# Double-buffered loading of the first head's weights in the attention phase, with semaphore bookkeeping in the tokeniser and router

A Trainium2 kernel in raw Bass, reviewed for correctness before it was run.

## The reference

~~~python
import numpy as np
import jax
import jax.numpy as jnp
def _softmax(x, axis=-1):
    return jax.nn.softmax(x, axis=axis)
def _gelu(x):
    return jax.nn.gelu(x, approximate=True)
def _silu(x):
    return jax.nn.silu(x)
def _sigmoid(x):
    return jax.nn.sigmoid(x)
def _layernorm(x, axis=-1, eps=1e-05):
    m = jnp.mean(x, axis=axis, keepdims=True)
    v = jnp.var(x, axis=axis, keepdims=True)
    return (x - m) / jnp.sqrt(v + eps)
def _scatter_add(tgt, idx, src, axis=0):
    return tgt.at[idx].add(src)
def _segment_sum(src, seg, n):
    return jax.ops.segment_sum(src, seg, n)
kernel_name = 'mk_audio_tower_d1_tok_audfeat2048_r4_b63ad5'
def setup_inputs(seed: int=0):
    np.random.seed(seed)
    _w = jnp.asarray
    def _rec_inputs():
        import jax
        import jax.numpy as jnp
        _rk = jax.random.key(seed)
        x = -0.000392918 + 0.999932 * jax.random.normal(jax.random.fold_in(_rk, 1), (128, 375, 64), jnp.float32)
        return x
    x = _rec_inputs()
    def _L0_tok_setup():
        import jax, jax.numpy as jnp
        import numpy as np
        TIN = 16
        FEAT = 64
        IN_DIM = TIN * FEAT
        HDIM = 512
        EPS = 1e-06
        def layer_norm(x, gamma, beta, eps):
            mu = jnp.mean(x, axis=-1, keepdims=True)
            var = jnp.mean(jnp.square(x - mu), axis=-1, keepdims=True)
            return (x - mu) * jax.lax.rsqrt(var + eps) * gamma + beta
        key = jax.random.key(seed)
        ks = jax.random.split(key, 4)
        x = jax.random.normal(ks[0], (64, 1024, FEAT), dtype=jnp.float32)
        W = jax.random.normal(ks[1], (IN_DIM, HDIM), dtype=jnp.float32) / np.sqrt(IN_DIM)
        b = jnp.zeros((HDIM,), dtype=jnp.float32)
        g1 = jnp.ones((IN_DIM,), dtype=jnp.float32)
        b1 = jnp.zeros((IN_DIM,), dtype=jnp.float32)
        g2 = jnp.ones((HDIM,), dtype=jnp.float32)
        b2 = jnp.zeros((HDIM,), dtype=jnp.float32)
        return {'x': x, 'W': W, 'b': b, 'g1': g1, 'b1': b1, 'g2': g2, 'b2': b2}
    _L0_tok_all = _L0_tok_setup()
    _L0_tok_in = {k: v for k, v in _L0_tok_all.items() if k in ('W', 'b', 'g1', 'b1', 'g2', 'b2')}
    del _L0_tok_all
    def _L0_attn_setup():
        import jax, jax.numpy as jnp
        import numpy as np
        EPS = 1e-06
        N_REP = 4
        def _qk_norm(a):
            a32 = a.astype(jnp.float32)
            var = jnp.mean(jnp.square(a32), axis=-1, keepdims=True)
            return (a32 * jax.lax.rsqrt(var + EPS)).astype(a.dtype)
        key = jax.random.key(seed)
        ks = jax.random.split(key, 5)
        B, Tq, C, H, D, Hkv = (2, 512, 512, 16, 128, 4)
        s = 0.02
        return {'x_q': jax.random.normal(ks[0], (B, Tq, C), dtype=jnp.float32), 'Wq': jax.random.normal(ks[1], (C, H, D), dtype=jnp.float32) * s, 'Wk': jax.random.normal(ks[2], (C, Hkv, D), dtype=jnp.float32) * s, 'Wv': jax.random.normal(ks[3], (C, Hkv, D), dtype=jnp.float32) * s, 'Wo': jax.random.normal(ks[4], (H * D, C), dtype=jnp.float32) * s}
    _L0_attn_all = _L0_attn_setup()
    _L0_attn_in = {k: v for k, v in _L0_attn_all.items() if k in ('Wq', 'Wk', 'Wv', 'Wo')}
    del _L0_attn_all
    def _L0_ffn_setup():
        import jax, jax.numpy as jnp
        import numpy as np
        BS, SLEN, DIM, HID, E, TOPK = (4, 512, 512, 448, 8, 2)
        key = jax.random.key(seed)
        ks = jax.random.split(key, 9)
        s = 0.02
        return {'x': jax.random.normal(ks[0], (BS, SLEN, DIM), jnp.float32), 'gate_w': jax.random.normal(ks[1], (DIM, E), jnp.float32) * s, 'w1': jax.random.normal(ks[2], (E, DIM, HID), jnp.float32) * s, 'w2': jax.random.normal(ks[3], (E, HID, DIM), jnp.float32) * s, 'w3': jax.random.normal(ks[4], (E, DIM, HID), jnp.float32) * s, 'sw1': jax.random.normal(ks[5], (DIM, HID), jnp.float32) * s, 'sw2': jax.random.normal(ks[6], (HID, DIM), jnp.float32) * s, 'sw3': jax.random.normal(ks[7], (DIM, HID), jnp.float32) * s, 'expert_bias': jnp.zeros((E,), jnp.float32)}
    _L0_ffn_all = _L0_ffn_setup()
    _L0_ffn_in = {k: v for k, v in _L0_ffn_all.items() if k in ('gate_w', 'w1', 'w2', 'w3', 'sw1', 'sw2', 'sw3', 'expert_bias')}
    del _L0_ffn_all
    return {'x': x, 'L0_tok_W': _L0_tok_in['W'], 'L0_tok_b': _L0_tok_in['b'], 'L0_tok_g1': _L0_tok_in['g1'], 'L0_tok_b1': _L0_tok_in['b1'], 'L0_tok_g2': _L0_tok_in['g2'], 'L0_tok_b2': _L0_tok_in['b2'], 'L0_attn_Wq': _L0_attn_in['Wq'], 'L0_attn_Wk': _L0_attn_in['Wk'], 'L0_attn_Wv': _L0_attn_in['Wv'], 'L0_attn_Wo': _L0_attn_in['Wo'], 'L0_ffn_gate_w': _L0_ffn_in['gate_w'], 'L0_ffn_w1': _L0_ffn_in['w1'], 'L0_ffn_w2': _L0_ffn_in['w2'], 'L0_ffn_w3': _L0_ffn_in['w3'], 'L0_ffn_sw1': _L0_ffn_in['sw1'], 'L0_ffn_sw2': _L0_ffn_in['sw2'], 'L0_ffn_sw3': _L0_ffn_in['sw3'], 'L0_ffn_expert_bias': _L0_ffn_in['expert_bias']}
def reference(x, L0_tok_W, L0_tok_b, L0_tok_g1, L0_tok_b1, L0_tok_g2, L0_tok_b2, L0_attn_Wq, L0_attn_Wk, L0_attn_Wv, L0_attn_Wo, L0_ffn_gate_w, L0_ffn_w1, L0_ffn_w2, L0_ffn_w3, L0_ffn_sw1, L0_ffn_sw2, L0_ffn_sw3, L0_ffn_expert_bias):
    import jax
    import jax.numpy as jnp
    def _L0_tok_ref(x, W, b, g1, b1, g2, b2):
        import jax, jax.numpy as jnp
        import numpy as np
        TIN = 16
        FEAT = 64
        IN_DIM = TIN * FEAT
        HDIM = 512
        EPS = 1e-06
        def layer_norm(x, gamma, beta, eps):
            mu = jnp.mean(x, axis=-1, keepdims=True)
            var = jnp.mean(jnp.square(x - mu), axis=-1, keepdims=True)
            return (x - mu) * jax.lax.rsqrt(var + eps) * gamma + beta
        bsz, T, F = x.shape
        n_patch = T // TIN
        x = x[:, :n_patch * TIN, :].reshape(bsz, n_patch, TIN * F)
        x = layer_norm(x, g1, b1, EPS)
        x = jnp.einsum('bpd,dh->bph', x, W) + b
        return layer_norm(x, g2, b2, EPS)
    def _L0_attn_ref(x_q, Wq, Wk, Wv, Wo):
        import jax, jax.numpy as jnp
        import numpy as np
        EPS = 1e-06
        N_REP = 4
        def _qk_norm(a):
            a32 = a.astype(jnp.float32)
            var = jnp.mean(jnp.square(a32), axis=-1, keepdims=True)
            return (a32 * jax.lax.rsqrt(var + EPS)).astype(a.dtype)
        B, Tq, C = x_q.shape
        D = Wq.shape[-1]
        q = jnp.einsum('btc,chd->bthd', x_q, Wq)
        k = jnp.einsum('btc,chd->bthd', x_q, Wk)
        v = jnp.einsum('btc,chd->bthd', x_q, Wv)
        q = _qk_norm(q)
        k = _qk_norm(k)
        k = jnp.repeat(k, N_REP, axis=2)
        v = jnp.repeat(v, N_REP, axis=2)
        scale = jnp.asarray(1.0 / np.sqrt(D), dtype=q.dtype)
        logits = jnp.einsum('bqhd,bkhd->bhqk', q, k) * scale
        attn = jax.nn.softmax(logits, axis=-1)
        out = jnp.einsum('bhqk,bkhd->bqhd', attn, v)
        out = out.reshape(B, Tq, -1)
        return out @ Wo
    def _L0_ffn_ref(x, gate_w, w1, w2, w3, sw1, sw2, sw3, expert_bias):
        import jax, jax.numpy as jnp
        import numpy as np
        BS, SLEN, DIM, HID, E, TOPK = (4, 512, 512, 448, 8, 2)
        bs, slen, dim = x.shape
        T = bs * slen
        xf = x.reshape(T, dim)
        scores = jax.nn.softmax((xf @ gate_w).astype(jnp.float32), axis=-1)
        _, sel = jax.lax.top_k(scores + expert_bias[None, :], TOPK)
        top_scores = jnp.take_along_axis(scores, sel, axis=1)
        flat_sel = sel.reshape(-1)
        counts = jnp.bincount(flat_sel, length=E).astype(jnp.int32)
        order = jnp.argsort(flat_sel, stable=True)
        top_scores_sorted = top_scores.reshape(-1)[order]
        token_idx = order // TOPK
        routed_in = xf[token_idx] * top_scores_sorted[:, None]
        h = jax.nn.silu(jax.lax.ragged_dot(routed_in, w1, counts)) * jax.lax.ragged_dot(routed_in, w3, counts)
        routed_out = jax.lax.ragged_dot(h, w2, counts)
        out = jax.nn.silu(xf @ sw1) * (xf @ sw3) @ sw2
        out = out.at[token_idx].add(routed_out)
        return out.reshape(bs, slen, dim)
    h = _L0_tok_ref(x, L0_tok_W, L0_tok_b, L0_tok_g1, L0_tok_b1, L0_tok_g2, L0_tok_b2)
    h = h + _L0_attn_ref(_layernorm(h, axis=-1), L0_attn_Wq, L0_attn_Wk, L0_attn_Wv, L0_attn_Wo)
    h = h + _L0_ffn_ref(_layernorm(h, axis=-1), L0_ffn_gate_w, L0_ffn_w1, L0_ffn_w2, L0_ffn_w3, L0_ffn_sw1, L0_ffn_sw2, L0_ffn_sw3, L0_ffn_expert_bias)
    return h
_drawn_inputs = setup_inputs
def setup_inputs(seed=0):
    import zlib
    import numpy as np
    out = dict(_drawn_inputs(seed))
    spreads = {'L0_tok_b': (0.0, 0.1),
     'L0_tok_g1': (1.0, 0.2),
     'L0_tok_b1': (0.0, 0.1),
     'L0_tok_g2': (1.0, 0.2),
     'L0_tok_b2': (0.0, 0.1),
     'L0_ffn_expert_bias': (0.0, 0.8)}
    factors = {'L0_ffn_gate_w': 8.0,
     'L0_ffn_w1': 8.0,
     'L0_ffn_w2': 8.0,
     'L0_ffn_w3': 8.0,
     'L0_ffn_sw1': 8.0,
     'L0_ffn_sw2': 8.0,
     'L0_ffn_sw3': 8.0}
    for name, (base, spread) in spreads.items():
        noise = np.random.default_rng([zlib.crc32(name.encode()), seed]).standard_normal(out[name].shape)
        drawn = base * np.exp(spread * noise) if base else spread * noise
        out[name] = jnp.asarray(drawn.astype(out[name].dtype))
    for name, factor in factors.items():
        out[name] = (out[name] * factor).astype(out[name].dtype)
    return out
~~~

## The kernel before

This version passed the check below.

Parts that the change does not touch are left out, as marked.

~~~python
from contextlib import ExitStack
import numpy as np
import concourse.bass as bass
from concourse import mybir
ALU = mybir.AluOpType
ACT = mybir.ActivationFunctionType
AX = mybir.AxisListType
F32 = mybir.dt.float32
F32R = mybir.dt.float32r
U32 = mybir.dt.uint32
P = 128
BATCH, FRAMES, FEAT, TIN = 128, 375, 64, 16
NPATCH = FRAMES // TIN
IN_DIM = TIN * FEAT
DIM = 512
TOK = BATCH * NPATCH
WSEQ = 16
WT = WSEQ * NPATCH
WIN = TOK // WT
ROWS = [128, 128, WT - 256]
TPW = len(ROWS)
KC = DIM // P
XC = IN_DIM // P
EPS_TOK = 1e-6
EPS_LN = 1e-5
# ... lines 26 to 34 left out
TPU = 2 * TPW
UNITS = WIN // 2
# ... lines 37 to 59 left out
def tokenise(nc, x, W, b, g1, b1, g2, b2, ident, h_sb, normed_t):
    with ExitStack() as ctx:
        def sb(name, shape, dt=F32):
            return ctx.enter_context(nc.sbuf_tensor(name, shape, dt))
        def sem(name):
            return ctx.enter_context(nc.semaphore(name))
# ... lines 66 to 90 left out
        xt_ps = ctx.enter_context(nc.psum_tensor("xt_ps", [P, 4, KC, P], F32))
        acc = ctx.enter_context(nc.psum_tensor("acc", [P, 2, DIM], F32))
        ht_ps = ctx.enter_context(nc.psum_tensor("ht_ps", [P, 2, KC, P], F32))
        consts_in = sem("consts_in")
        w_in = [sem(f"w_in{c}") for c in range(XC)]
        x_in = [sem(f"x_in{j}") for j in range(TPW)]
        b1_spread = sem("b1_spread")
        w_hi_ready = sem("w_hi_ready")
        w_ready = sem("w_ready")
        bias_mm = sem("bias_mm")
        bias_ready = sem("bias_ready")
        consts_set = sem("consts_set")
        stats_done = [sem(f"stats_done{i}") for i in range(3)]
        mv_done = [sem(f"mv_done{i}") for i in range(3)]
        var_ready = [sem(f"var_ready{i}") for i in range(3)]
        shift_steps = [sem(f"shift_steps{i}") for i in range(3)]
        rstd_ready = [sem(f"rstd_ready{i}") for i in range(3)]
        xhat_ready = sem("xhat_ready")
        xt_done = sem("xt_done")
        xt_hi_done = sem("xt_hi_done")
        xt_lo_done = sem("xt_lo_done")
        acc_done = sem("acc_done")
        proj_ready = sem("proj_ready")
        centred = sem("centred")
        h_ready = sem("h_ready")
        norm3_ready = sem("norm3_ready")
        ht_done = sem("ht_done")
        ht_hi_done = sem("ht_hi_done")
# ... lines 119 to 124 left out
        def _(sp):
# ... lines 126 to 130 left out
            def load_weights():
                for c in range(XC):
                    sp.dma_start(w_raw[:, c, :], W[c * P:c * P + P, :]).then_inc(w_in[c], 16)
            def load(at):
                (u, i), j = at, at[1] % TPW
# ... lines 136 to 151 left out
        def _(pool):
# ... lines 153 to 158 left out
            pool.wait_ge(consts_in, 16 * 5)
            for c in range(XC):
                pool.tensor_scalar(b1_wide[:, c, :], zeros[:], b1_col[:, c:c + 1], None, ALU.add)\
                    .then_inc(b1_spread, 1)
            def power(n, at):
                i, R, N = at[1] % 3, rows_of(at[1]), number(at)
                col = slice(i, i + 1)
                pool.wait_ge(mv_done[n], N + 1)
                pool.tensor_tensor(ve[n][0:R, col], mv[n][0:R, i, 1:2], eps[0:R, n:n + 1], ALU.add)\
                    .then_inc(var_ready[n], 1)
                if n != 1:
                    pool.tensor_tensor(shift[n][0:R, col], mv[n][0:R, i, 0:1], minus_one[0:R, :], ALU.mult)\
                        .then_inc(shift_steps[n], 1)
                pool.wait_ge(var_ready[n], N + 1)
                power = pool.tensor_tensor(rstd[n][0:R, col], ve[n][0:R, col], minus_half[0:R, :], ALU.pow)
                if n == 1:
                    power.then_inc(rstd_ready[n], 1)
                    return
                power.then_inc(shift_steps[n], 1)
                pool.wait_ge(shift_steps[n], 2 * N + 2)
                pool.tensor_tensor(shift[n][0:R, col], shift[n][0:R, col], rstd[n][0:R, col], ALU.mult)\
                    .then_inc(rstd_ready[n], 1)
            def store(at):
                (u, i), j = at, at[1] % TPW
                pool.wait_ge(ht_lo_done, number(at) + 1)
                pool.dma_start(normed_t[u * 2 + i // TPW, :, :, :, 128 * j:128 * j + ROWS[j]],
                             ht[:, i % 3, :, :, 0:ROWS[j]].bitcast(F32)).then_inc(ht_stored[i % 3], 16)
            def step(u, i):
                for n, lag in enumerate((0, PROJ, LN2)):
                    if at := back(u, i, lag):
                        power(n, at)
                if at := back(u, i, HT):
# ... lines 191 to 193 left out
        def _(act):
            def weights_high():
                act.wait_ge(consts_in, 16 * 5)
                for c in range(XC):
                    act.wait_ge(w_in[c], 16)
                    act.activation(w_hi[:, c, :], w_raw[:, c, :], ACT.Identity, scale=g1_col[:, c:c + 1])\
                        .then_inc(w_hi_ready, 1)
# ... lines 201 to 213 left out
            def h_high(at):
                i, R = at[1], rows_of(at[1])
                act.wait_ge(ht_done, number(at) + 1)
                if not first(at, 3):
                    act.wait_ge(ht_stored[i % 3], 16 * (at[0] * 2 + i // 3))
                act.copy(ht[:, i % 3, 0, :, 0:R], ht_ps[:, i % 2, :, 0:R]).then_inc(ht_hi_done, 1)
            def step(u, i):
                if at := back(u, i, XHAT):
# ... lines 222 to 225 left out
                if at := back(u, i, LN3):
                    R = rows_of(at[1])
# ... lines 228 to 236 left out
        def _(pe):
            pe.wait_ge(b1_spread, XC)
            for c in range(XC):
                pe.wait_ge(w_in[c], 16)
                mm = pe.matmul(acc[:, 0, :], b1_wide[:, c, :], w_raw[:, c, :], start=c == 0, stop=c == XC - 1)
            mm.then_inc(bias_mm, 1)
# ... lines 243 to 286 left out
        def _(dve):
            def weights_low():
                for c in range(XC):
                    dve.wait_ge(w_hi_ready, c + 1)
                    dve.scalar_tensor_tensor(w_lo[:, c, :], w_raw[:, c, :], g1_col[:, c:c + 1],
                                             w_hi[:, c, :].bitcast(F32), ALU.mult, ALU.subtract).then_inc(w_ready, 1)
                dve.wait_ge(bias_mm, 1)
                dve.tensor_tensor(bias_row[:], acc[:, 0, :], bias_row[:], ALU.add).then_inc(bias_ready, 1)
# ... lines 295 to 306 left out
            def step(u, i):
# ... lines 308 to 333 left out
                if at := in2:
                    k, s, R = at[1] % 2, at[1] % 3, rows_of(at[1])
                    dve.wait_ge(rstd_ready[1], number(at) + 1)
                    dve.scalar_tensor_tensor(proj[0:R, k, :], proj[0:R, k, :], mv[1][0:R, s, 0:1], g2_row[0:R, :],
                                             ALU.subtract, ALU.mult).then_inc(centred, 1)
                if out3:
                    mean_and_variance(1, out3)
# ... lines 341 to 347 left out
                if at := back(u, i, HT):
                    k, R = at[1], rows_of(at[1])
                    dve.wait_ge(ht_hi_done, number(at) + 1)
                    dve.tensor_tensor(ht[:, k % 3, 1, :, 0:R], ht_ps[:, k % 2, :, 0:R],
                                      ht[:, k % 3, 0, :, 0:R].bitcast(F32), ALU.subtract).then_inc(ht_lo_done, 1)
                if in2:
                    mean_and_variance(2, in2)
            tile_steps(dve, HT, step)
HEADS, KV_HEADS, HD = 16, 4, 128
REP = HEADS // KV_HEADS
GSEQ = 4
GT = GSEQ * NPATCH
GPW = WSEQ // GSEQ
QW = REP * HD
WCOLS = QW + 2 * HD + DIM
WPART = WCOLS // 2
EPS_QK = 1e-6
MASKED = -16384.0
BF16 = mybir.dt.bfloat16
TURNS = KV_HEADS * WIN // 2
TURNS_HEAD = WIN // 2
def attend(nc, Wq, Wk, Wv, Wo, ident, h_sb, normed_t):
    with ExitStack() as ctx:
        def sb(name, shape, dt=F32):
            return ctx.enter_context(nc.sbuf_tensor(name, shape, dt))
        def sem(name):
            return ctx.enter_context(nc.semaphore(name))
# ... lines 375 to 392 left out
        o_t = sb("o_t", [P, 2, REP, WT], F32R)
        ident_b = sb("ident_b", [GT, GT], BF16)
        mask = sb("mask", [GT, REP, GT], BF16)
        ones = sb("ones", [GT, 2], F32R)
        rden_col = sb("rden_col", [GT, REP])
        kv_ps = ctx.enter_context(nc.psum_tensor("kv_ps", [P, GPW, 2 * HD], F32))
        proj_ps = ctx.enter_context(nc.psum_tensor("proj_ps", [P, 2, DIM], F32))
        turn_ps = ctx.enter_context(nc.psum_tensor("turn_ps", [P, 2, DIM], F32))
        o_ps = ctx.enter_context(nc.psum_tensor("o_ps", [P, DIM], F32))
        den_ps = ctx.enter_context(nc.psum_tensor("den_ps", [P, DIM], F32))
        consts = sem("aconsts")
        mask_steps = sem("mask_steps")
        w_in = sem("aw_in")
        w_hi_done = sem("aw_hi_done")
        w_lo_done = sem("aw_lo_done")
        hn_in = [sem(f"hn_in{i}") for i in range(2)]
        raw_done = sem("raw_done")
        squared = sem("squared")
        summed = sem("summed")
        var_ready = sem("avar_ready")
        rs_ready = sem("rs_ready")
        normalised = sem("normalised")
        turned = sem("turned")
        turned_hi = sem("turned_hi")
        turned_lo = sem("turned_lo")
# ... lines 418 to 421 left out
        p_hi_done = sem("p_hi_done")
        p_lo_done = sem("p_lo_done")
        pv_done = sem("pv_done")
        den_done = sem("den_done")
        rden_ready = sem("rden_ready")
        rden_spread = sem("rden_spread")
        rden_taken = sem("rden_taken")
        o_norm_ready = sem("o_norm_ready")
        o_hi_done = sem("o_hi_done")
        o_lo_done = sem("o_lo_done")
        out_done = sem("out_done")
        h_added = sem("h_added")
        K = 1
        TILE_AT = [0, None, 1, 2]
        def count(at):
            return at[0] * 2 + at[1]
        def first_step(at, n=1):
            return isinstance(at[0], int) and count(at) < n
        def steps(eng, step):
            def both(u, i):
                step(earlier(u, i, 0, TURNS, 2), earlier(u, i, 1, TURNS, 2))
            run_steps(eng, TURNS, 2, 1, both)
        def slot(at):
            return at[0] // TURNS_HEAD % 2
        def part_source(head, c, half):
            rows = bass.ds(c * P, P)
            if half == 0:
# ... lines 449 to 452 left out
        def next_part(at):
            u, i = at
            return (u // TURNS_HEAD + 1) % 2, u % TURNS_HEAD, slice(i * WPART, i * WPART + WPART)
        block = ctx.enter_context(nc.Block())
        @block.sync
        def _(sp):
            def load_hn(at):
                u, i = at
                if not first_step(at, 2):
                    sp.wait_ge(raw_done, 4 * (count(at) - 1))
                sp.dma_start(hn[:, i, :, :, :].bitcast(F32), normed_t[bass.ds((u % TURNS_HEAD) * 2 + i, 1)]
                             .rearrange("a p s c t -> (a p) s c t")).then_inc(hn_in[i], 16)
            def load_part(head, c, half):
                for col, src, n in part_source(head, c, half):
                    sp.dma_start(w_raw[:, col:col + n], src).then_inc(w_in, 16)
            load_hn((0, 0))
            for n in range(2 * KC):
                if n:
                    sp.wait_ge(w_lo_done, n)
                load_part(0, n // 2, n % 2)
            def step(front, rear):
                if front:
                    if not first_step(front):
                        load_hn(front)
                    u, i = front
                    sp.wait_ge(w_lo_done, 2 * KC + count(front))
                    load_part((u // TURNS_HEAD + 1) % KV_HEADS, u % TURNS_HEAD, i)
            steps(sp, step)
        @block.gpsimd
        def _(pool):
            pool.memset(minus_half[:], -0.5).then_inc(consts, 1)
            pool.memset(ones[:].bitcast(F32), 1.0).then_inc(consts, 1)
            pool.tensor_copy(ident_b[:], ident[0:GT, 0:GT]).then_inc(consts, 1)
            pool.memset(mask[:], 0.0).then_inc(mask_steps, 1)
            for j in range(GSEQ):
                part = mask[:, :, j * NPATCH:j * NPATCH + NPATCH]
                for side, (base, sign) in enumerate(((-j * NPATCH, 1), (j * NPATCH + NPATCH - 1, -1))):
                    pool.wait_ge(mask_steps, 1 + 2 * j + side)
# ... lines 491 to 493 left out
            pool.wait_ge(consts, 3)
            def step(front, rear):
                if front:
                    for s in range(4):
                        R = GT if s == K else ROWS[TILE_AT[s]]
                        pool.wait_ge(var_ready, 4 * count(front) + s + 1)
                        pool.tensor_tensor(rs[0:R, s, :], var[0:R, s, :], minus_half[0:R, :], ALU.pow)\
                            .then_inc(rs_ready, 1)
            steps(pool, step)
        @block.scalar
        def _(act):
            for n in range(2 * KC):
                act.wait_ge(w_in, 32 * (n + 1))
                act.copy(w_hi[:, 0, n // 2, n % 2 * WPART:n % 2 * WPART + WPART], w_raw[:]).then_inc(w_hi_done, 1)
            def step(front, rear):
                f, r = front and count(front), rear and count(rear)
                def exponent(g):
                    act.wait_ge(scores_done, 4 * r + g + 1)
                    if g >= 2 or not first_step(rear):
                        act.wait_ge(p_lo_done, 4 * r + g - 1)
                    act.activation(e[:, g % 2, :], turn_ps[0:GT, g % 2, 0:REP * GT], ACT.Exp,
                                   scale=float(HD) ** -0.5).then_inc(exp_done, 1)
                    if g >= 2 or not first_step(rear):
                        act.wait_ge(pv_done, 4 * r + g - 1)
                    act.wait_ge(exp_done, 4 * r + g + 1)
                    act.copy(p_hi[:, g % 2, :], e[:, g % 2, :]).then_inc(p_hi_done, 1)
                def square(s):
                    act.wait_ge(raw_done, 4 * f + s + 1)
# ... lines 522 to 530 left out
                def values_high():
                    if rear:
                        act.wait_ge(pv_done, 4 * r + 4)
                    act.wait_ge(normalised, 4 * f + K + 1)
                    act.copy(v[:, 0], kv_ps[0:GT, :, HD:2 * HD]).then_inc(v_hi_done, 1)
                def take_reciprocals(g):
                    act.wait_ge(rden_spread, 4 * r + g + 1)
                    if g or not first_step(rear):
                        act.wait_ge(o_norm_ready, 4 * r + g)
                    act.copy(rden[:], den_ps[:, 0:REP * GT]).then_inc(rden_taken, 1)
                def out_high(g):
                    act.wait_ge(o_norm_ready, 4 * r + g + 1)
# ... lines 543 to 546 left out
                def turned_high(s):
# ... lines 548 to 550 left out
                    if s == K:
                        act.copy(k_t[:, 0, :], turn_ps[:, s % 2, 0:WT]).then_inc(turned_hi, 1)
                    else:
                        j, R = TILE_AT[s], ROWS[TILE_AT[s]]
# ... lines 555 to 574 left out
                if front:
                    square(2)
                    turned_high(0)
                if rear:
                    take_reciprocals(3)
                    out_high(3)
                if front:
                    values_high()
                    square(3)
                    for s in range(1, 4):
                        turned_high(s)
                    into, c, cols = next_part(front)
                    act.wait_ge(w_in, 32 * (2 * KC + f + 1))
                    if rear:
                        act.wait_ge(out_done, TPW * (r + 1))
                    act.copy(w_hi[:, bass.ds(into, 1), bass.ds(c, 1), cols].rearrange("p a b n -> p (a b n)"), w_raw[:])\
                        .then_inc(w_hi_done, 1)
            steps(act, step)
        @block.tensor
        def _(pe):
            pe.wait_ge(mask_steps, 1 + 2 * GSEQ)
            pe.wait_ge(consts, 3)
            def products(out, pairs, start, stop):
                for n, (lhs, rhs) in enumerate(pairs):
                    mm = pe.matmul(out, lhs, rhs, start=start and n == 0, stop=stop and n == len(pairs) - 1)
                return mm
            def weights(at, c, cols):
                return [w[:, bass.ds(slot(at), 1), c, cols].rearrange("p a n -> p (a n)") for w in (w_hi, w_lo)]
            def step(front, rear):
                f, r = front and count(front), rear and count(rear)
                def query(j, chunks=range(KC)):
                    i, R = front[1], ROWS[j]
                    if j == 0:
                        pe.wait_ge(hn_in[i], 16 * (front[0] + 1))
                        pe.wait_ge(w_lo_done, 2 * KC + (front[0] // TURNS_HEAD) * WIN)
                    if j < 2 and rear and not first_step(rear):
                        pe.wait_ge(h_added, TPW * (r - 1) + 2 + j)
# ... lines 612 to 630 left out
                def turn(s):
                    R = GT if s == K else ROWS[TILE_AT[s]]
# ... lines 633 to 671 left out
                def output(j):
                    R = ROWS[j]
# ... lines 674 to 733 left out
                if rear:
                    output(1)
                if front:
                    turn(3)
                if rear:
                    output(2)
            steps(pe, step)
        @block.vector
        def _(dve):
            for n in range(2 * KC):
                cols = slice(n % 2 * WPART, n % 2 * WPART + WPART)
                dve.wait_ge(w_hi_done, n + 1)
                dve.tensor_tensor(w_lo[:, 0, n // 2, cols], w_raw[:], w_hi[:, 0, n // 2, cols].bitcast(F32),
                                  ALU.subtract).then_inc(w_lo_done, 1)
            def step(front, rear):
                f, r = front and count(front), rear and count(rear)
                def probs_low(g):
                    dve.wait_ge(p_hi_done, 4 * r + g + 1)
                    dve.tensor_tensor(p_lo[:, g % 2, :], e[:, g % 2, :], p_hi[:, g % 2, :].bitcast(F32), ALU.subtract)\
                        .then_inc(p_lo_done, 1)
                def sums(s):
                    R = GT if s == K else ROWS[TILE_AT[s]]
                    dve.wait_ge(squared, 4 * f + s + 1)
                    dve.tensor_reduce(ssq[0:R, s, :], squares[0:R, :].rearrange("p (h d) -> p h d", h=REP), AX.X,
                                      ALU.add).then_inc(summed, 1)
                    dve.wait_ge(summed, 4 * f + s + 1)
                    dve.tensor_scalar(var[0:R, s, :], ssq[0:R, s, :], 1.0 / HD, EPS_QK, ALU.mult, ALU.add)\
                        .then_inc(var_ready, 1)
                def normalise(s):
                    R = GT if s == K else ROWS[TILE_AT[s]]
# ... lines 764 to 786 left out
                def out_low(g):
                    dve.wait_ge(o_hi_done, 4 * r + g + 1)
                    cols = slice(g * GT, g * GT + GT)
                    dve.tensor_tensor(o_t[:, 1, :, cols], o_norm[:].rearrange("p (h t) -> p h t", h=REP),
                                      o_t[:, 0, :, cols].bitcast(F32), ALU.subtract).then_inc(o_lo_done, 1)
                def turned_low(s):
                    dve.wait_ge(turned_hi, 4 * f + s + 1)
                    if s == K:
                        dve.tensor_tensor(k_t[:, 1, :], turn_ps[:, s % 2, 0:WT], k_t[:, 0, :].bitcast(F32),
                                          ALU.subtract).then_inc(turned_lo, 1)
                    else:
                        j, R = TILE_AT[s], ROWS[TILE_AT[s]]
                        cols = slice(j * P, j * P + R)
                        dve.tensor_tensor(q_t[:, 1, :, cols],
                                          turn_ps[:, s % 2, 0:REP * R].rearrange("p (h t) -> p h t", h=REP),
                                          q_t[:, 0, :, cols].bitcast(F32), ALU.subtract).then_inc(turned_lo, 1)
                def add(j):
                    R = ROWS[j]
# ... lines 805 to 859 left out
                if front:
                    into, c, cols = next_part(front)
                    dve.wait_ge(w_hi_done, 2 * KC + f + 1)
                    hi, lo = (w[:, bass.ds(into, 1), bass.ds(c, 1), cols].rearrange("p a b n -> p (a b n)")
                              for w in (w_hi, w_lo))
                    dve.tensor_tensor(lo, w_raw[:], hi.bitcast(F32), ALU.subtract).then_inc(w_lo_done, 1)
            steps(dve, step)
EXPERTS, HID = 8, 448
MC = -(-HID // P)
HCS = [min(P, HID - m * P) for m in range(MC)]
MAIN = HID // P * P
LAST = HID - MAIN
assert 2 * LAST == P
GATE_AT = HID + LAST
PARTS = [(0, "up", slice(0, HID)), (HID, "gate", slice(MAIN, HID)), (GATE_AT, "gate", slice(0, MAIN))]
# ... lines 875 to 882 left out
TILES = WIN * TPW
SLOTS = 256
BLOCKS = (2 * TOK + EXPERTS * (SLOTS - 1)) // SLOTS
LIMITS = -(-TOK // SLOTS)
def route_and_share(nc, gate_w, bias, sw1, sw2, sw3, ident, h_sb, normed_t, rows, table, slots, expert_of):
    with ExitStack() as ctx:
        def sb(name, shape, dt=F32):
            return ctx.enter_context(nc.sbuf_tensor(name, shape, dt))
        def sem(name):
            return ctx.enter_context(nc.semaphore(name))
# ... lines 893 to 934 left out
        w2_hi = sb("sw2_hi", [P, MC, DIM], F32R)
        w2_lo = sb("sw2_lo", [P, MC, DIM], F32R)
        xt = sb("sxt", [P, 2, 2, KC, WT], F32R)
        gated = sb("gated", [P, 2, WT])
        hidden = sb("hidden", [P, 2, WT])
        hid_hi = sb("hid_hi", [P, MC, WT], F32R)
        hid_lo = sb("hid_lo", [P, MC, WT], F32R)
        ht_ps = ctx.enter_context(nc.psum_tensor("fht_ps", [P, 2, KC, P], F32))
        gu_ps = ctx.enter_context(nc.psum_tensor("gu_ps", [P, 2, 2, DIM], F32))
        y_ps = ctx.enter_context(nc.psum_tensor("y_ps", [P, 2, DIM], F32))
        consts_in = sem("fconsts_in")
        consts = sem("fconsts")
        valid_steps = sem("valid_steps")
        w_in = sem("sw_in")
        gate_hi_done = sem("gate_hi_done")
        gate_ready = sem("gate_ready")
        w_hi_done = sem("sw_hi_done")
        w_lo_done = sem("sw_lo_done")
        stats_done = sem("fstats_done")
        mv_done = sem("fmv_done")
        var_ready = sem("fvar_ready")
        rstd_ready = sem("frstd_ready")
        norm_ready = sem("fnorm_ready")
        rows_stored = [sem(f"rows_stored{k}") for k in range(3)]
        ht_done = sem("fht_done")
# ... lines 960 to 981 left out
        NORM, LOW, LOGITS = 1, 2, 3
        block = ctx.enter_context(nc.Block())
        @block.sync
        def _(sp):
            sp.dma_start(gate[:], gate_w.rearrange("(c p) e -> p c e", p=P)).then_inc(consts_in, 16)
            sp.dma_start(bias_row[:], bias.partition_broadcast(P)).then_inc(consts_in, 16)
            for at, w, cols in PARTS:
                sp.dma_start(raw[:, :, at:at + cols.stop - cols.start],
                             {"up": sw3, "gate": sw1}[w][:, cols].rearrange("(c p) n -> p c n", p=P)).then_inc(w_in, 16)
            whole = HID // P
            sp.dma_start(raw2[:, 0:whole, :], sw2[0:whole * P, :].rearrange("(c p) n -> p c n", p=P)).then_inc(w_in, 16)
            sp.dma_start(raw2[0:HCS[-1], MC - 1, :], sw2[whole * P:HID, :]).then_inc(w_in, 16)
            def store_rows(at):
                (u, i), j, R = at, at[1] % TPW, rows_of(at[1])
# ... lines 996 to 1019 left out
        def _(pool):
# ... lines 1021 to 1054 left out
            for n in range(TILES):
                R = ROWS[n % TPW]
# ... lines 1057 to 1062 left out
        def _(act):
            act.wait_ge(consts_in, 32)
            act.copy(gate_hi[:], gate[:]).then_inc(gate_hi_done, 1)
            def high(at):
                i, R = at[1], rows_of(at[1])
                act.wait_ge(ht_done, number(at) + 1)
                if not first(at, 3):
                    act.wait_ge(ht_stored[i % 3], 16 * (at[0] * 2 + i // 3))
                    act.wait_ge(gate_done, number(at) - 2)
                act.copy(ht[:, i % 3, 0, :, 0:R], ht_ps[:, i % 2, :, 0:R]).then_inc(ht_hi_done, 1)
            def step(u, i):
                if at := back(u, i, NORM):
                    high(at)
            tile_steps(act, NORM, step)
            act.wait_ge(w_in, 16 * 5)
            act.copy(w13_hi[:], raw[:]).then_inc(w_hi_done, 1)
            for c in range(MC):
                act.copy(w2_hi[0:HCS[c], c, :], raw2[0:HCS[c], c, :]).then_inc(w_hi_done, 1)
            act.wait_ge(centred, 1)
            act.activation(scores[:], work[:], ACT.Exp).then_inc(exp_done, 1)
            def window(u, i):
                n = u * 2 + i
                for m in range(MC):
# ... lines 1086 to 1091 left out
                    if m == 0 and not (known and n == 0):
                        act.wait_ge(y_done, TPW * n)
                    act.copy(hid_hi[0:HCS[m], m, :], hidden[0:HCS[m], m % 2, :]).then_inc(hid_hi_done, 1)
            run_steps(act, WIN // 2, 2, 0, window)
        @block.tensor
        def _(pe):
# ... lines 1098 to 1134 left out
            def window(u, i):
                n, known = u * 2 + i, isinstance(u, int)
                pe.wait_ge(xt_in[i], 16 * (u + 1))
                if known and n == 0:
                    pe.wait_ge(w_lo_done, 1 + MC)
                    pe.wait_ge(slots_ready, 4)
                for m in range(MC):
# ... lines 1142 to 1151 left out
                for j in range(TPW):
                    R = ROWS[j]
# ... lines 1154 to 1167 left out
        def _(dve):
            dve.wait_ge(gate_hi_done, 1)
            dve.tensor_tensor(gate_lo[:], gate[:], gate_hi[:].bitcast(F32), ALU.subtract).then_inc(gate_ready, 1)
            dve.wait_ge(consts, 6)
            def step(u, i):
# ... lines 1173 to 1190 left out
                if at := back(u, i, LOW):
                    k, R = at[1], rows_of(at[1])
                    dve.wait_ge(ht_hi_done, number(at) + 1)
                    dve.tensor_tensor(ht[:, k % 3, 1, :, 0:R], ht_ps[:, k % 2, :, 0:R],
                                      ht[:, k % 3, 0, :, 0:R].bitcast(F32), ALU.subtract).then_inc(ht_lo_done, 1)
                if at := back(u, i, LOGITS):
                    k, R = at[1], rows_of(at[1])
# ... lines 1198 to 1214 left out
            then(dve.tensor_reduce(best[:], logits[:], AX.X, ALU.max))
            dve.tensor_tensor(work[:], logits[:], over_experts(best[:]), ALU.subtract).then_inc(centred, 1)
            dve.wait_ge(exp_done, 1)
            then(dve.tensor_reduce(best[:], scores[:], AX.X, ALU.add))
# ... lines 1219 to 1261 left out
            dve.tensor_scalar(turnstile[:], turnstile[:], 1.0, None, ALU.mult).then_inc(slots_ready, 1)
            dve.wait_ge(w_hi_done, 1 + MC)
            dve.tensor_tensor(w13_lo[:], raw[:], w13_hi[:].bitcast(F32), ALU.subtract).then_inc(w_lo_done, 1)
            for c in range(MC):
                dve.tensor_tensor(w2_lo[0:HCS[c], c, :], raw2[0:HCS[c], c, :], w2_hi[0:HCS[c], c, :].bitcast(F32),
                                  ALU.subtract).then_inc(w_lo_done, 1)
            def window(u, i):
                n, known = u * 2 + i, isinstance(u, int)
# ... lines 1270 to 1280 left out
                for j in range(TPW):
                    R = ROWS[j]
# ... lines 1283 to 1286 left out
def run_experts(nc, w1, w2, w3, ident, rows, table, expert_of, routed_out):
    with ExitStack() as ctx:
        def sb(name, shape, dt=F32):
            return ctx.enter_context(nc.sbuf_tensor(name, shape, dt))
        def sem(name):
            return ctx.enter_context(nc.semaphore(name))
        HALVES = SLOTS // P
# ... lines 1294 to 1310 left out
        xt_ps = ctx.enter_context(nc.psum_tensor("ext_ps", [P, HALVES, KC, P], F32))
        gu_ps = ctx.enter_context(nc.psum_tensor("egu_ps", [P, MC, 2, SLOTS], F32))
        y_ps = ctx.enter_context(nc.psum_tensor("ey_ps", [P, HALVES, DIM], F32))
# ... lines 1314 to 1332 left out
        BTURNS = BLOCKS // 2
        assert BLOCKS % 2 == 0
        def steps(eng, step):
            def three(u, i):
                step(*(earlier(u, i, n, BTURNS, 2) for n in range(3)))
            run_steps(eng, BTURNS, 2, 2, three, peeled=2)
        def count(at):
            return at[0] * 2 + at[1]
        def is_first(at, n=1):
# ... lines 1342 to 1344 left out
        def _(sp):
            def step(after, front, rear):
                if after:
                    f = count(after)
                    e = sp.value_load(expert_of[0:1, bass.ds(f, 1)], min_val=0, max_val=EXPERTS - 1)
                    for c in range(KC):
                        if not is_first(after):
                            sp.wait_ge(w_lo_done, KC * (f - 1) + c + 1)
                        for at, w, cols in PARTS:
                            sp.dma_start(raw[:, c, at:at + cols.stop - cols.start],
                                         w13[w][bass.ds(e, 1), c * P:c * P + P, cols]
                                         .rearrange("a p n -> (a p) n")).then_inc(w_in[c], 16)
                        sp.dma_start(raw2[0:HCS[c], c, :], w2[bass.ds(e, 1), c * P:c * P + HCS[c], :]
                                     .rearrange("a p n -> (a p) n")).then_inc(w_in[c], 16)
            steps(sp, step)
        @block.gpsimd
# ... lines 1361 to 1381 left out
        def _(act):
            def step(after, front, rear):
                f, r = front and count(front), rear and count(rear)
                def weights(at, c):
                    i, n = at[1], count(at)
                    act.wait_ge(w_in[c], 64 * (n + 1))
                    if c == 0 and not is_first(at, 2):
                        act.wait_ge(gu_done, MC * (n - 1))
                    act.copy(w13_hi[:, i, c], raw[:, c]).then_inc(w_hi_done, 1)
                    if c == 0 and not is_first(at, 2):
                        act.wait_ge(down_done, (MC - 1) * (n - 2) + 1)
                    if c == 1 and not is_first(at, 2):
                        act.wait_ge(y_done, HALVES * (n - 1))
                    act.copy(w2_hi[0:HCS[c], i, c, :], raw2[0:HCS[c], c, :]).then_inc(w_hi_done, 1)
                def rows_high(half):
                    act.wait_ge(turned, HALVES * f + half + 1)
                    act.copy(xt_hi[:, front[1], :, half * P:half * P + P], xt_ps[:, half]).then_inc(turned_hi, 1)
                def silu(m):
                    act.wait_ge(gu_done, MC * r + m + 1)
# ... lines 1401 to 1403 left out
                def hidden_high(m):
                    act.wait_ge(hidden_ready, MC * r + m + 1)
                    if m == 0 and not is_first(rear):
                        act.wait_ge(y_done, HALVES * r)
                    act.copy(hid_hi[0:HCS[m], m, :], hidden[0:HCS[m], m % 2, :]).then_inc(hid_hi_done, 1)
                def take(half):
                    act.wait_ge(y_done, HALVES * r + half + 1)
                    if not is_first(rear):
                        act.wait_ge(y_stored[half], 16 * r)
                    act.copy(y[:, half, :], y_ps[:, half, :]).then_inc(y_taken, 1)
                def store(half):
                    act.wait_ge(y_taken, HALVES * r + half + 1)
# ... lines 1416 to 1437 left out
        def _(pe):
            def step(after, front, rear):
                f, r = front and count(front), rear and count(rear)
                def gate_and_up(m):
# ... lines 1442 to 1446 left out
                    for k, cols in enumerate(products_of(m)):
                        for c in range(KC):
                            if m == 0 and k == 0:
                                pe.wait_ge(w_lo_done, KC * r + c + 1)
                            w, wl = w13_hi[:, i, c, cols], w13_lo[:, i, c, cols]
                            for q, (lhs, rhs) in enumerate(((w, xt_hi), (wl, xt_hi), (w, xt_lo))):
# ... lines 1453 to 1489 left out
        def _(dve):
            def step(after, front, rear):
                f, r = front and count(front), rear and count(rear)
                def weights(at, c):
                    i = at[1]
                    dve.wait_ge(w_hi_done, 2 * (KC * count(at) + c + 1))
                    dve.tensor_tensor(w13_lo[:, i, c], raw[:, c], w13_hi[:, i, c].bitcast(F32), ALU.subtract)
                    dve.tensor_tensor(w2_lo[0:HCS[c], i, c, :], raw2[0:HCS[c], c, :],
# ... lines 1498 to 1534 left out
def combine(nc, h_sb, slots, routed_out, out):
    RING = 6
    flat = out.rearrange("b p d -> (b p) d")
    with ExitStack() as ctx:
        picked = ctx.enter_context(nc.sbuf_tensor("picked", [P, RING, 2, DIM], F32))
        picked_in = [ctx.enter_context(nc.semaphore(f"picked_in{k}")) for k in range(RING)]
        added = ctx.enter_context(nc.semaphore("added"))
        stored = ctx.enter_context(nc.semaphore("out_stored"))
        block = ctx.enter_context(nc.Block())
        @block.gpsimd
        def _(pool):
            for n in range(TILES):
                R = ROWS[n % TPW]
# ... lines 1548 to 1554 left out
        def _(dve):
            for n in range(TILES):
                R = ROWS[n % TPW]
# ... lines 1558 to 1571 left out
def build(nc, x, W, b, g1, b1, g2, b2, Wq, Wk, Wv, Wo, gate_w, w1, w2, w3, sw1, sw2, sw3, bias, out):
    normed_t = nc.dram_tensor("normed_t", (WIN, P, 2, KC, WT), F32).ap()
    rows = nc.dram_tensor("rows", (TOK, DIM), F32).ap()
    table = nc.dram_tensor("table", (BLOCKS * SLOTS, 2), U32).ap()
    routed_out = nc.dram_tensor("routed_out", (BLOCKS * SLOTS, DIM), F32).ap()
    with ExitStack() as ctx:
        ident = ctx.enter_context(nc.sbuf_tensor("ident", [P, P], F32))
        h_sb = ctx.enter_context(nc.sbuf_tensor("h_sb", [P, WIN * TPW, DIM], F32))
# ... lines 1580 to 1582 left out
        slots = ctx.enter_context(nc.sbuf_tensor("slots", [P, 2, TILES], U32))
        expert_of = ctx.enter_context(nc.sbuf_tensor("expert_of", [1, BLOCKS], U32))
# ... lines 1585 to 1587 left out
def constants(nc, ident):
    with nc.semaphore("cleared") as cleared, nc.Block() as block:
# ... lines 1590 to 1595 left out
_INS = ['x', 'L0_tok_W', 'L0_tok_b', 'L0_tok_g1', 'L0_tok_b1', 'L0_tok_g2', 'L0_tok_b2', 'L0_attn_Wq', 'L0_attn_Wk',
        'L0_attn_Wv', 'L0_attn_Wo', 'L0_ffn_gate_w', 'L0_ffn_w1', 'L0_ffn_w2', 'L0_ffn_w3', 'L0_ffn_sw1',
        'L0_ffn_sw2', 'L0_ffn_sw3', 'L0_ffn_expert_bias']
def kernel(**inputs):
# ... lines 1600 to 1604 left out
    for name in _INS:
        a = _np.ascontiguousarray(inputs[name])
        arrays[f"in_{name}"] = a
        args.append(nc.dram_tensor(f"in_{name}", a.shape, mybir.dt.from_np(a.dtype), kind="ExternalInput").ap())
    args.append(nc.dram_tensor("out_dram", (BATCH, NPATCH, DIM), F32, kind="ExternalOutput").ap())
# ... lines 1610 to 1612 left out
~~~

## The change

The attention prologue splits the first head's weights into high and low parts, eight pieces in all, and used to pass every piece through the single staging buffer `w_raw`. The new version alternates between `w_raw` and the still idle `normed` tile, each with its own arrival semaphore, so that the load of one piece overlaps the split of the previous one. The `hn` load moves behind the first two pieces, and `w_in` now counts only the steady-state loads. Two semaphores are saved elsewhere (`shift_steps` shrinks to two, `valid_steps` goes) to pay for the two added.

~~~diff
--- before.py
+++ after.py
@@ -102,9 +102,9 @@
         consts_set = sem("consts_set")
         stats_done = [sem(f"stats_done{i}") for i in range(3)]
         mv_done = [sem(f"mv_done{i}") for i in range(3)]
         var_ready = [sem(f"var_ready{i}") for i in range(3)]
-        shift_steps = [sem(f"shift_steps{i}") for i in range(3)]
+        shift_steps = [sem(f"shift_steps{i}") for i in range(2)]
         rstd_ready = [sem(f"rstd_ready{i}") for i in range(3)]
         xhat_ready = sem("xhat_ready")
         xt_done = sem("xt_done")
         xt_hi_done = sem("xt_hi_done")
@@ -167,16 +167,16 @@
                 pool.tensor_tensor(ve[n][0:R, col], mv[n][0:R, i, 1:2], eps[0:R, n:n + 1], ALU.add)\
                     .then_inc(var_ready[n], 1)
                 if n != 1:
                     pool.tensor_tensor(shift[n][0:R, col], mv[n][0:R, i, 0:1], minus_one[0:R, :], ALU.mult)\
-                        .then_inc(shift_steps[n], 1)
+                        .then_inc(shift_steps[n // 2], 1)
                 pool.wait_ge(var_ready[n], N + 1)
                 power = pool.tensor_tensor(rstd[n][0:R, col], ve[n][0:R, col], minus_half[0:R, :], ALU.pow)
                 if n == 1:
                     power.then_inc(rstd_ready[n], 1)
                     return
-                power.then_inc(shift_steps[n], 1)
-                pool.wait_ge(shift_steps[n], 2 * N + 2)
+                power.then_inc(shift_steps[n // 2], 1)
+                pool.wait_ge(shift_steps[n // 2], 2 * N + 2)
                 pool.tensor_tensor(shift[n][0:R, col], shift[n][0:R, col], rstd[n][0:R, col], ALU.mult)\
                     .then_inc(rstd_ready[n], 1)
             def store(at):
                 (u, i), j = at, at[1] % TPW
@@ -401,8 +401,9 @@
         o_ps = ctx.enter_context(nc.psum_tensor("o_ps", [P, DIM], F32))
         den_ps = ctx.enter_context(nc.psum_tensor("den_ps", [P, DIM], F32))
         consts = sem("aconsts")
         mask_steps = sem("mask_steps")
+        first_in = [sem(f"afirst_in{c}") for c in range(2)]
         w_in = sem("aw_in")
         w_hi_done = sem("aw_hi_done")
         w_lo_done = sem("aw_lo_done")
         hn_in = [sem(f"hn_in{i}") for i in range(2)]
@@ -430,8 +431,9 @@
         o_hi_done = sem("o_hi_done")
         o_lo_done = sem("o_lo_done")
         out_done = sem("out_done")
         h_added = sem("h_added")
+        first_raw = [w_raw[:], normed[:].rearrange("p a n -> p (a n)")[:, 0:WPART]]
         K = 1
         TILE_AT = [0, None, 1, 2]
         def count(at):
             return at[0] * 2 + at[1]
@@ -461,22 +463,25 @@
                 if not first_step(at, 2):
                     sp.wait_ge(raw_done, 4 * (count(at) - 1))
                 sp.dma_start(hn[:, i, :, :, :].bitcast(F32), normed_t[bass.ds((u % TURNS_HEAD) * 2 + i, 1)]
                              .rearrange("a p s c t -> (a p) s c t")).then_inc(hn_in[i], 16)
+            for n in range(2 * KC):
+                if n >= 2:
+                    sp.wait_ge(w_lo_done, n - 1)
+                for col, src, width in part_source(0, n // 2, n % 2):
+                    sp.dma_start(first_raw[n % 2][:, col:col + width], src).then_inc(first_in[n % 2], 16)
+                if n == 1:
+                    load_hn((0, 0))
             def load_part(head, c, half):
                 for col, src, n in part_source(head, c, half):
                     sp.dma_start(w_raw[:, col:col + n], src).then_inc(w_in, 16)
-            load_hn((0, 0))
-            for n in range(2 * KC):
-                if n:
-                    sp.wait_ge(w_lo_done, n)
-                load_part(0, n // 2, n % 2)
             def step(front, rear):
                 if front:
                     if not first_step(front):
                         load_hn(front)
                     u, i = front
-                    sp.wait_ge(w_lo_done, 2 * KC + count(front))
+                    if not first_step(front):
+                        sp.wait_ge(w_lo_done, 2 * KC + count(front))
                     load_part((u // TURNS_HEAD + 1) % KV_HEADS, u % TURNS_HEAD, i)
             steps(sp, step)
         @block.gpsimd
         def _(pool):
@@ -502,10 +507,11 @@
             steps(pool, step)
         @block.scalar
         def _(act):
             for n in range(2 * KC):
-                act.wait_ge(w_in, 32 * (n + 1))
-                act.copy(w_hi[:, 0, n // 2, n % 2 * WPART:n % 2 * WPART + WPART], w_raw[:]).then_inc(w_hi_done, 1)
+                cols = slice(n % 2 * WPART, n % 2 * WPART + WPART)
+                act.wait_ge(first_in[n % 2], 32 * (n // 2 + 1))
+                act.copy(w_hi[:, 0, n // 2, cols], first_raw[n % 2]).then_inc(w_hi_done, 1)
             def step(front, rear):
                 f, r = front and count(front), rear and count(rear)
                 def exponent(g):
                     act.wait_ge(scores_done, 4 * r + g + 1)
@@ -583,9 +589,9 @@
                     square(3)
                     for s in range(1, 4):
                         turned_high(s)
                     into, c, cols = next_part(front)
-                    act.wait_ge(w_in, 32 * (2 * KC + f + 1))
+                    act.wait_ge(w_in, 32 * (f + 1))
                     if rear:
                         act.wait_ge(out_done, TPW * (r + 1))
                     act.copy(w_hi[:, bass.ds(into, 1), bass.ds(c, 1), cols].rearrange("p a b n -> p (a b n)"), w_raw[:])\
                         .then_inc(w_hi_done, 1)
@@ -742,10 +748,10 @@
         def _(dve):
             for n in range(2 * KC):
                 cols = slice(n % 2 * WPART, n % 2 * WPART + WPART)
                 dve.wait_ge(w_hi_done, n + 1)
-                dve.tensor_tensor(w_lo[:, 0, n // 2, cols], w_raw[:], w_hi[:, 0, n // 2, cols].bitcast(F32),
-                                  ALU.subtract).then_inc(w_lo_done, 1)
+                dve.tensor_tensor(w_lo[:, 0, n // 2, cols], first_raw[n % 2],
+                                  w_hi[:, 0, n // 2, cols].bitcast(F32), ALU.subtract).then_inc(w_lo_done, 1)
             def step(front, rear):
                 f, r = front and count(front), rear and count(rear)
                 def probs_low(g):
                     dve.wait_ge(p_hi_done, 4 * r + g + 1)
@@ -943,9 +949,8 @@
         gu_ps = ctx.enter_context(nc.psum_tensor("gu_ps", [P, 2, 2, DIM], F32))
         y_ps = ctx.enter_context(nc.psum_tensor("y_ps", [P, 2, DIM], F32))
         consts_in = sem("fconsts_in")
         consts = sem("fconsts")
-        valid_steps = sem("valid_steps")
         w_in = sem("sw_in")
         gate_hi_done = sem("gate_hi_done")
         gate_ready = sem("gate_ready")
         w_hi_done = sem("sw_hi_done")
~~~

## The check

The check is the build for the chip, then a run in the instruction-level simulator with its race detector on. The run must end, and the outputs must be finite and agree with the reference within bounds. The ways it can end:

A. it passes
B. a data race: two accesses to the same memory (SBUF, PSUM or DRAM) that nothing orders, a PSUM bank conflict among them
C. a semaphore race: a wait that different increments can meet, or an increment or clear that is not ordered with a wait and can change what the wait sees
D. deadlock or hang: instructions wait on each other for ever, whether the build finds the cycle, the simulator stops, or the run times out
E. NaN or inf turns up in an output or on the way
F. wrong values: finite, but they differ from the reference by more than the check allows
G. a read of memory that was never written or still holds another tile's data, or an access out of bounds
H. the build refuses the kernel: no space, an operand or instruction that the hardware rules do not allow, or a check of the builder such as low-precision accumulation
I. the chip stops the program with an error

## The review, before the run

**Least trusted place: the first steady-state load into `w_raw`.**

`first_raw[0]` is `w_raw[:]`, so prologue pieces 0, 2, 4 and 6 use `w_raw`, and pieces 1, 3, 5 and 7 use `normed`. With KC = 4, SP issues the following:
- n = 0 and n = 1 have no wait; `load_hn((0, 0))` follows n = 1.
- n = 2 to 7 wait `w_lo_done >= n - 1`, that is 1 to 6. This covers piece n - 2, the previous user of the same buffer. DVE had itself waited `w_hi_done`, so ACT's read is covered too. Inside the loop this is right.
- The last wait is n = 7, `w_lo_done >= 6`. It proves that pieces 0 to 5 are finished and says nothing of piece 6.

Then comes `step` with front = (0, 0). `first_step(front)` is true, since count is 0 and u is an int. `load_hn` is skipped, and so is the newly guarded `sp.wait_ge(w_lo_done, 2 * KC + count(front))`. `load_part` writes `w_raw` at once.

Piece 6 still lives there. Its DMA was issued after `w_lo_done >= 5`. ACT reads it after `first_in[0] >= 128`, and DVE reads it after `w_hi_done >= 7`. The overwrite needs `w_lo_done >= 7`; the old code waited for 8.

No other wait stands between the n = 7 load and this `load_part`. Queue order does not help, because the readers are ACT and DVE. The Trainium skill's page on DMA also says that two DMAs on one queue are not ordered in their writes.

The overlap is real in time as well. SP passes n = 7 when piece 5 is split, about one split after piece 6's DMA was issued. A DMA's fixed cost is around 2 µs, so piece 6 may not even have landed. Its 640-column copy and subtract then run while the new bytes arrive. Left to run, `w_lo` for chunk 3, half 0 could be the next head's raw values minus this head's high part. The detector should report the unordered accesses first.

**Checked and found safe**
- `first_in` counts: two DMAs per piece give 32. Waits are 32, 64, 96 and 128 on each semaphore. A later piece on the same semaphore is issued only after the earlier wait was met, so no wait can be filled by the wrong increments.
- `w_in` rebased: nothing in the prologue increments it now. ACT waits `32 * (f + 1)`, matching two DMAs per step.
- Later steps: count 1 waits `w_lo_done >= 9`, which is step 0's own split. Only count 0 is uncovered.
- `normed` reuse: piece 7 is split before `w_lo_done` reaches 8. PE's `query(0)` waits `2 * KC`, and the chain `raw_done`, `squared`, `summed`, `var_ready`, `rs_ready` leads to DVE's first write of `normed`. Ordered.
- `normed` capacity: WPART is 640. The declaration is not shown; a [P, 2, 512] F32 tile would fit. Its rank and dtype are taken on trust.
- `hn` load moved: same semaphore and count, and `first_step(at, 2)` still means no wait is needed. PE still waits `hn_in`.
- `shift_steps[n // 2]`: n = 0 maps to 0, n = 2 maps to 1, and n = 1 never reaches it. Each keeps two increments per tile against `2 * N + 2`.
- Loop names: `width` replaces the inner `n`, so the piece index is not clobbered.
- Deadlock: removing a wait cannot add one. The prologue chain DMA, ACT, DVE, SP always advances.
- `valid_steps` removal: safe only if the omitted router lines do not use it, which is a small build risk.
- Numerics and shapes of the split are unchanged.

Chances: A 3%, B 89%, C 1%, D 1%, E 0.5%, F 2%, G 0.5%, H 2.5%, I 0.5%.

Forecast: B.

## The result

The version failed with a data race.

~~~text
RaceCondition: Single-core race (core 0)
WRITE(aw_raw) without proper synchronization with prior op WRITE(aw_raw) that updates afirst_in0 to 112, but this WRITE only waited on afirst_in0 >= 96. Both are SDMA packets (numbered per (queue, engine) ring, over the whole run, in the order their producers registered them): prior is packets on HWDGE queue of SP (qSPDynamicHW) engines 0,1,2,3,4,5,6,7,8,9,10,11,12,13,14,15 (#82 on engine 0); current is packets on HWDGE queue of SP (qSPDynamicHW) engines 0,1,2,3,4,5,6,7,8,9,10,11,12,13,14,15 (#86 on engine 0): same ring (engine 0), but no packet from #82 up to (not including) #86 carries DMB o [cut]
Prior Instruction I-2073 :  SP DMACopy wait:S[aw_lo_done]>=5 out=[dt.float32@aw_raw_set:[[640, 128], [1, 512]]] in=[dt.float32@in_L0_attn_Wq_set+786432:[[2048, 128], [1, 512]]] queue=qSPDynamicHW mode=Copy oob_is_err=True cce_op=AluOpType.bypass single_packet=False ant_dge_precooked=True  update:S[afirst_in0]+=16
Current Instruction I-2078 :  SP DMACopy out=[dt.float32@aw_raw_set:[[640, 128], [1, 512]]] in=[dt.float32@in_L0_attn_Wq_set+512:[[2048, 128], [1, 512]]] queue=qSPDynamicHW mode=Copy oob_is_err=True cce_op=AluOpType.bypass single_packet=False ant_dge_precooked=True  update:S[aw_in]+=16
~~~

## The repair

A later version passed the same check. Against the failing version:

~~~diff
--- before.py
+++ after.py
@@ -473,20 +473,19 @@
                     load_hn((0, 0))
             def load_part(head, c, half):
                 for col, src, n in part_source(head, c, half):
                     sp.dma_start(w_raw[:, col:col + n], src).then_inc(w_in, 16)
             def step(front, rear):
                 if front:
                     if not first_step(front):
                         load_hn(front)
                     u, i = front
-                    if not first_step(front):
-                        sp.wait_ge(w_lo_done, 2 * KC + count(front))
+                    sp.wait_ge(w_lo_done, 2 * KC + count(front))
                     load_part((u // TURNS_HEAD + 1) % KV_HEADS, u % TURNS_HEAD, i)
             steps(sp, step)
         @block.gpsimd
         def _(pool):
             pool.memset(minus_half[:], -0.5).then_inc(consts, 1)
             pool.memset(ones[:].bitcast(F32), 1.0).then_inc(consts, 1)
             pool.tensor_copy(ident_b[:], ident[0:GT, 0:GT]).then_inc(consts, 1)
             pool.memset(mask[:], 0.0).then_inc(mask_steps, 1)
             for j in range(GSEQ):
~~~

## Why

**The fault.** The guard added in SP's `step` is wrong:

`if not first_step(front):`
`    sp.wait_ge(w_lo_done, 2 * KC + count(front))`

For front = (0, 0), `first_step` is true. SP therefore reaches `load_part` with no wait in `step` itself, and `load_part` writes `w_raw`.

The prologue does not make that wait unnecessary. `first_raw[n % 2]` sends the even pieces, 0, 2, 4 and 6, to `w_raw`. Its waits are `sp.wait_ge(w_lo_done, n - 1)`, so the last one, at n = 7, asks for 6. That proves pieces 0 to 5 are split. The last user of `w_raw` is piece 6, whose split is the seventh increment.

**The message, counted out.**
- Each piece has two DMAs of 16. After pieces 0, 2 and 4, `first_in[0]` stands at 96. Piece 6's first DMA brings it to 112, the value the tool names.
- The prior instruction waits `S[aw_lo_done]>=5`, which is n - 1 for n = 6. Its source offset 786432 is 384 × 2048, the first row of chunk 3. This is piece 6.
- The current instruction updates `aw_in` and has source offset 512. With `QW` = 512 that is the first column of head 1 in chunk 0, which is the first steady-state load. It carries no wait.
- "only waited on afirst_in0 >= 96" is what SP knows indirectly. `w_lo_done >= 6` means DVE split piece 5, which followed ACT's copy of piece 5. That copy came after ACT's wait for piece 4, `32 * (4 // 2 + 1)` = 96.

So two DMA writes into the same `w_raw` bytes are unordered. Both are on SP's queue, but the message does not accept that as order: it says no packet between them carries a DMB, and is then cut off. By the code, ACT's copy and DVE's subtraction of piece 6 are also unordered with the new write. The report shows only the write against write.

**The repair.** It removes the guard, so the first step waits for `2 * KC + 0` = 8. The prologue makes exactly eight increments of `w_lo_done`, so at 8 every split is finished. DVE's split of piece 6 followed `w_hi_done >= 7`, and ACT's copy of that piece followed `first_in[0] >= 128`. The landing of piece 6 and both reads of it now come before the overwrite. This is a cure and does not merely silence the check.

Waiting for 7 would cover piece 6, because piece 7 lives in `normed`; that variant is not run.

The repair is this one hunk, and the version with it passed. The `normed` staging buffer, the `first_in` semaphores, the rebased `w_in` count, the moved `load_hn`, the `shift_steps` change and the removal of `valid_steps` all stay in that version. None of them is the cause.

**Not settled.** No run shows which values would have come out wrong, or whether the two writes actually overlapped in simulated time.

## On a chip

It could do harm: the Trainium skill's page on DMA says that two DMAs through one engine and queue are not ordered in their writes, and by the code nothing holds the new load until ACT and DVE have read piece 6. The split of head 0's chunk 3 could then use head 1's weights, or late bytes of piece 6 could spoil the next load. Whether this happens depends on timing, and no chip run is shown.

## The review in hindsight

The review was right in both cause and letter. The deciding step was counting the last prologue wait against the last user of the buffer: "The last wait is n = 7, `w_lo_done >= 6`. It proves that pieces 0 to 5 are finished and says nothing of piece 6." It then followed SP into the first step with both guarded lines skipped.

It also closed the escape through queue order, noting that DMAs on one queue are not ordered in their writes and that "piece 6 may not even have landed". That is the write-against-write pair the tool reported, although the review dwelt more on the ACT and DVE reads.

The places it took on trust, the shape of `normed` and the removal of `valid_steps`, stand unchanged in the version that passed.

## What to carry to other kernels

When a prologue goes from one staging buffer to two, its waits trail by two pieces, so on leaving the loop the last two pieces are both unproven. Count the last wait in the prologue against the last piece in each buffer before dropping a wait on the first steady-state trip. Two DMA writes from one queue into the same bytes still need a completion wait between them; the order of issue is not enough.
